# A change to a kernel

A Trainium2 kernel in raw Bass. Each change is traced through the code before it is run; then its result is given, and at the end why.

## The inputs

From the reference program:

~~~python
kernel_name = 'mk_adaln_d1_jaxref_r8_2d99ca'
_drawn_inputs = setup_inputs
def setup_inputs(seed: int=0):
    np.random.seed(seed)
    _w = jnp.asarray
    def _L0_attn_setup():
        import jax, jax.numpy as jnp
        import numpy as np
        B, S, D = (2, 256, 128)
        H = 16
        DK = 128
        DV = 128
        EPS = 1e-05
        key = jax.random.key(seed)
        k1, k2, k3, k4 = jax.random.split(key, 4)
        x = jax.random.normal(k1, (B, S, D), dtype=jnp.float32)
        Wq = jax.random.normal(k2, (DK, D), dtype=jnp.float32) * 0.02
        Wk = jax.random.normal(k3, (DK, D), dtype=jnp.float32) * 0.02
        Wv = jax.random.normal(k4, (DV, D), dtype=jnp.float32) * 0.02
        return {'x': x, 'Wq': Wq, 'Wk': Wk, 'Wv': Wv}
    _L0_attn_in = _L0_attn_setup()
    def _L0_ffn_setup():
        import jax, jax.numpy as jnp
        import numpy as np
        B, S, D, H, E, K = (2, 256, 128, 256, 8, 2)
        key = jax.random.key(seed)
        ks = jax.random.split(key, 8)
        s_in = 1.0 / np.sqrt(D)
        s_hid = 1.0 / np.sqrt(H)
        return {'x': jax.random.normal(ks[0], (B, S, D), dtype=jnp.float32), 'w1': jax.random.normal(ks[1], (E, D, H), dtype=jnp.float32) * s_in, 'b1': jax.random.normal(ks[2], (E, H), dtype=jnp.float32) * 0.01, 'w2': jax.random.normal(ks[3], (E, D, H), dtype=jnp.float32) * s_in, 'b2': jax.random.normal(ks[4], (E, H), dtype=jnp.float32) * 0.01, 'w3': jax.random.normal(ks[5], (E, H, D), dtype=jnp.float32) * s_hid, 'b3': jax.random.normal(ks[6], (E, D), dtype=jnp.float32) * 0.01, 'gate_w': jax.random.normal(ks[7], (D, E), dtype=jnp.float32) * s_in}
    _L0_ffn_in = _L0_ffn_setup()
    _L0_c = _w((lambda *s: np.random.randn(*s).astype(np.float32) * 0.05)(16, 128))
    _L0_wmod = _w((lambda *s: np.random.randn(*s).astype(np.float32) * 0.05)(128, 6 * 128) * 128 ** (-0.5))
    _d = {'L0_attn_x': _L0_attn_in['x'], 'L0_attn_Wq': _L0_attn_in['Wq'], 'L0_attn_Wk': _L0_attn_in['Wk'], 'L0_attn_Wv': _L0_attn_in['Wv'], 'L0_ffn_w1': _L0_ffn_in['w1'], 'L0_ffn_b1': _L0_ffn_in['b1'], 'L0_ffn_w2': _L0_ffn_in['w2'], 'L0_ffn_b2': _L0_ffn_in['b2'], 'L0_ffn_w3': _L0_ffn_in['w3'], 'L0_ffn_b3': _L0_ffn_in['b3'], 'L0_ffn_gate_w': _L0_ffn_in['gate_w'], 'L0_c': _L0_c, 'L0_wmod': _L0_wmod}
    _x0 = _d['L0_attn_x']
    _d['L0_attn_x'] = jax.random.normal(jax.random.fold_in(jax.random.key(seed), 1), (16, 512, 128), dtype=_x0.dtype)
    del _x0
    return _d
def setup_inputs(seed=0):
    import zlib
    import numpy as np
    out = dict(_drawn_inputs(seed))
    spreads = {}
    factors = {'L0_attn_Wq': 8.0,
     'L0_attn_Wk': 8.0,
     'L0_attn_Wv': 8.0,
     'L0_ffn_b1': 50.381,
     'L0_ffn_b2': 53.035,
     'L0_ffn_b3': 30.673}
    for name, (base, spread) in spreads.items():
        noise = np.random.default_rng([zlib.crc32(name.encode()), seed]).standard_normal(out[name].shape)
        drawn = base * np.exp(spread * noise) if base else spread * noise
        out[name] = jnp.asarray(drawn.astype(out[name].dtype))
    for name, factor in factors.items():
        out[name] = (out[name] * factor).astype(out[name].dtype)
    return out
~~~

## The kernel

This version passes the check below. Parts that the changes do not touch are left out, as marked.

~~~python
from contextlib import ExitStack
import numpy as np
import concourse.bass as bass
from concourse import mybir
F32 = mybir.dt.float32
BF16 = mybir.dt.bfloat16
F32R = mybir.dt.float32r
U32 = mybir.dt.uint32
I32 = mybir.dt.int32
ALU = mybir.AluOpType
ACT = mybir.ActivationFunctionType
AX_X = mybir.AxisListType.X
P = 128
NB, S, D = 16, 512, 128
HEADS, DK = 16, 8
G = D // DK
TOK = S // HEADS
PARTS = 3
ROWS = PARTS * PARTS * DK
MROW = 96
QUADS = 16
STEPS = 4 * QUADS
LAG = 9
RELAYS_AHEAD = [(r, half) for r in range(10, QUADS) for half in range(1 + r % 2)]
RELAYS_LATE = [(r, half) for r in range(5) for half in range(1 + r % 2)]
TT = S // P
E, HID = 8, 256
HC = HID // P
EPS = 1e-5
DMA = 16
def misc_uses(b):
    uses = [
        (1, "max_rows", b - 1, 3), (2, "x_turn", b + 1, 0), (3, "q", b + 1, 0), (4, "mean", b - 2, 0),
        (5, "max_rows", b, 0), (6, "k", b + 1, 0), (7, "v", b + 1, 0), (8, "var", b - 2, 0),
        (9, "max_rows", b, 1), (11, "z_turn", b - 2, 0), (13, "max_rows", b, 2),
    ]
    return [u for u in uses if 0 <= u[2] < NB]
# ... lines 38 to 42 left out
MISC = misc_table()
MISC_PER_STAGE = len(misc_uses(5))
def misc_index(what, b, g=0):
    if isinstance(b, int):
        return MISC[(what, b, g)]
    return (b - 5) * MISC_PER_STAGE + MISC[(what, 5, g)]
def build(nc, x, wqT, wkT, wvT, w1, b1T, w2, b2T, w3, b3, gate_w, cT, wmod, out):
    ctx = ExitStack()
    with ctx:
        def sb(name, shape, dt=F32):
            return ctx.enter_context(nc.sbuf_tensor(name, shape, dt))
        def sem(name):
            return ctx.enter_context(nc.semaphore(name))
        def dram(name, shape, dt=F32):
            return nc.dram_tensor(name, shape, dt, kind="Internal").ap()
        q_dram = dram("q_dram", [PARTS, DK, G, S], BF16)
        k_dram = dram("k_dram", [PARTS, DK, G, S], BF16)
        v_dram = dram("v_dram", [S, D])
        h_dram = dram("h_dram", [NB, D, S])
        o_dram = dram("o_dram", [2, DK + 1, G, S])
# ... lines 63 to 73 left out
        w1_sb = sb("w1_sb", [P, E, HID])
        w2_sb = sb("w2_sb", [P, E, HID])
# ... lines 76 to 84 left out
        mod_abs = sb("mod_abs", [P, 2, NB])
        mod_sign = sb("mod_sign", [P, 2, NB])
        gb_rows = sb("gb_rows", [NB, D])
        k_land = sb("k_land", [P, G, S], BF16)
        v_land = sb("v_land", [P, HEADS * 4, DK])
        Vt = sb("Vt", [P, 2, HEADS * 4, 2 * DK])
        probs = sb("probs", [P, 8, S])
# ... lines 92 to 104 left out
        q_parts = sb("q_parts", [P, PARTS, S], BF16)
        k_parts = sb("k_parts", [P, PARTS, S], BF16)
# ... lines 107 to 144 left out
        pick = sb("pick", [P, 2, TT, E])
        w_dense = [sb(f"w_dense{i}", [P, TT, 32]) for i in range(2)]
        w_rows = [sb(f"w_rows{i}", [P, P]) for i in range(2)]
        with ExitStack() as attention:
            def sb_attention(name, shape):
                return attention.enter_context(nc.sbuf_tensor(name, shape, BF16))
            Qt0 = sb_attention("Qt0", [P, HEADS, S])
            Kt0 = sb_attention("Kt0", [P, HEADS, S])
            q_land = sb_attention("q_land", [P, G, S])
            Qt = [Qt0, sb_attention("Qt1", [P, HEADS, S])]
            Kt = [Kt0, sb_attention("Kt1", [P, HEADS, S])]
        hidden = [sb(f"hidden{i}", [P, S])[:] for i in range(4)]
        gate_act = sb("gate_act", [P, HC, S])
        acc = sb("acc", [P, 2, TT, D])
        x2 = sb("x2", [P, 2, TT, D])
        y_out = sb("y_out", [P, 2, TT, D])
        h2T = [sb(f"h2T{i}", [P, S])[:] for i in range(2)]
        f_norm = sb("f_norm", [P, TT, D])
        h_parts = [[sb(f"h_part{i}{j}", [P, S], F32R)[:] for j in range(2)] for i in range(2)]
        w1_parts = sb("w1_parts", [P, 2, E, HID], F32R)
        w2_parts = sb("w2_parts", [P, 2, E, HID], F32R)
        bank = [ctx.enter_context(nc.psum_tensor(f"bank{i}", [P, S], F32)) for i in range(8)]
        score_a = bank[0:3]
        score_b = bank[3:6]
        pv_bank = bank[6]
        misc = bank[7]
        misc_bf = misc[:].bitcast(BF16)
        def end_bank(b):
            return pv_bank if isinstance(b, int) and b == NB - 1 else misc
        def front_bank(b):
            return score_a[0] if isinstance(b, int) and b == 0 else misc
# ... lines 176 to 178 left out
        s_expert_w = sem("s_expert_w")
        s_const = sem("s_const")
        s_clear = sem("s_clear")
        s_c_silu = sem("s_c_silu")
        s_mod_mm = sem("s_mod_mm")
        s_mod_chain = sem("s_mod_chain")
        s_mod = sem("s_mod")
# ... lines 186 to 193 left out
        s_x_ve = sem("s_x_ve")
        s_x_rstd = sem("s_x_rstd")
# ... lines 196 to 199 left out
        s_split_k = [sem(f"s_split_k{i}") for i in range(4)]
        s_q_stored = sem("s_q_stored")
        s_k_stored = sem("s_k_stored")
        s_v_stored = sem("s_v_stored")
        s_q_landed = sem("s_q_landed")
        s_k_landed = sem("s_k_landed")
        s_q_relaid = sem("s_q_relaid")
        s_k_relaid = sem("s_k_relaid")
        s_v_relaid = sem("s_v_relaid")
        s_v_loaded = sem("s_v_loaded")
        s_a = sem("s_a")
# ... lines 211 to 213 left out
        s_b = sem("s_b")
# ... lines 215 to 230 left out
        s_y_rstd = sem("s_y_rstd")
# ... lines 232 to 235 left out
        s_w_first = sem("s_w_first")
        s_w_rest = sem("s_w_rest")
# ... lines 238 to 263 left out
        def over_stages(eng, stage):
            stage(0, 0)
            stage(1, 1)
            with eng.Fori(1, NB // 2 - 1, 1) as i:
                stage(2 * i, 0)
                stage(2 * i + 1, 1)
            for b in range(NB - 2, NB + 1):
                stage(b, b % 2)
        def b_is(b, n):
            return isinstance(b, int) and b == n
        def has(b, first, last):
            return not isinstance(b, int) or first <= b <= last
        def later(b, n=1):
            return not isinstance(b, int) or b >= n
        N_CONST = 11
        def wait_apart(eng, semaphore, value):
            if isinstance(value, bass.RuntimeValue):
                value = eng.to_reg(value)
            eng.wait_ge(s_const, N_CONST)
            eng.wait_ge(semaphore, value)
        def split(eng, src, rest, parts, done, k):
            eng.tensor_copy(parts[:, 0], src).then_inc(done[0], 1)
            eng.wait_ge(done[0], k + 1)
            eng.tensor_tensor(rest, src, parts[:, 0], ALU.subtract).then_inc(done[1], 1)
            wait_apart(eng, done[1], k + 1)
            eng.tensor_copy(parts[:, 1], rest).then_inc(done[2], 1)
            eng.wait_ge(done[2], k + 1)
            eng.tensor_tensor(parts[:, 2], rest, parts[:, 1], ALU.subtract).then_inc(done[3], 1)
        def relay_k(eng, par, g):
            eng.tensor_copy(
                Kt[par][:].rearrange("p n q -> p (n q)").bitcast(I32)
                .rearrange("p (n g s) -> p n g s", n=HEADS, g=G)[:, 4 * g:4 * g + 4],
                k_land[:].rearrange("p g s -> p (g s)").bitcast(I32)
                .rearrange("p (g n s) -> p n g s", n=HEADS, g=G)[:, 4 * g:4 * g + 4]).then_inc(s_k_relaid, 1)
        @block.sync
        def _(sp):
            for dst, src in (
# ... lines 301 to 304 left out
            def x_load(b):
                if later(b):
                    wait_apart(sp, s_x_norm, TT * b)
                sp.dma_start(x_in[:], x[b].rearrange("(t p) c -> p t c", p=P)).then_inc(s_x_in, DMA)
            def front_store(b, what):
                if what == "x_turn":
                    wait_apart(sp, s_misc_read, misc_index("x_turn", b) + 1)
                    sp.dma_start(h_dram[b], hT[:]).then_inc(s_h_stored, DMA)
                if what == "q":
                    sp.wait_ge(s_split_q[3], b + 1)
                    for i in range(PARTS):
                        sp.dma_start(q_dram[i].rearrange("d g s -> g d s"), q_parts[:, i]).then_inc(s_q_stored, DMA)
                if what == "k":
                    sp.wait_ge(s_split_k[3], b + 1)
                    for i in range(PARTS):
                        sp.dma_start(k_dram[i].rearrange("d g s -> g d s"), k_parts[:, i]).then_inc(s_k_stored, DMA)
                if what == "v":
                    sp.wait_ge(s_misc_read, misc_index("v", b) + 1)
                    sp.dma_start(v_dram.rearrange("(t p) c -> p t c", p=P), v_f[:]).then_inc(s_v_stored, DMA)
            def q_load(b):
                if later(b):
                    wait_apart(sp, s_q_relaid, HEADS * b)
                sp.wait_ge(s_q_stored, (b + 1) * PARTS * DMA)
                for i in range(PARTS):
                    row = i * PARTS * DK
                    sp.dma_start(q_land[row:row + PARTS * DK],
                                 q_dram[i:i + 1].rearrange("i d g s -> i d (g s)").broadcast_to([PARTS, DK, G * S]))\
                        .then_inc(s_q_landed, DMA)
            def k_load(b):
                if later(b):
                    wait_apart(sp, s_k_relaid, 4 * b)
                sp.wait_ge(s_k_stored, (b + 1) * PARTS * DMA)
                for i in range(PARTS):
                    row = i * PARTS * DK
                    sp.dma_start(k_land[row:row + PARTS * DK], k_dram.rearrange("j d g s -> (j d) g s"))\
                        .then_inc(s_k_landed, DMA)
            def v_load(b):
                if later(b):
                    wait_apart(sp, s_v_relaid, b)
                sp.wait_ge(s_v_stored, (b + 1) * DMA)
                for g in range(4):
                    sp.dma_start(
                        v_land[32 * g:32 * g + TOK].rearrange("p (n i) d -> p n (i d)", n=HEADS),
                        v_dram.rearrange("(n p) (g w) -> g p n w", p=TOK, g=4)[g]).then_inc(s_v_loaded, DMA)
            def max_move(b, par, g):
                sp.wait_ge(s_misc_read, misc_index("max_rows", b, g) + 1)
                for i in range(PARTS):
                    sp.dma_start(Qt[par][MROW + i:MROW + i + 1, 4 * g:4 * g + 4]
                                 .rearrange("o h (c p) -> o (h c) p", p=P), max_rows[16 * i:16 * i + 16])\
                        .then_inc(s_max_moved, DMA)
            def o_store(b, par, g):
                sp.wait_ge(s_o, 4 * b + g + 1)
                for h in range(4):
                    sp.dma_start(
                        o_dram[par, :, :, P * g + TOK * h:P * g + TOK * h + TOK],
                        o_sb[32 * h:32 * h + DK + 1, g % 2, :].rearrange("d (g s) -> d g s", s=TOK))\
                        .then_inc(s_o_stored[g % 2], DMA)
# ... lines 362 to 391 left out
            def stage(b, par):
# ... lines 393 to 409 left out
                    o_store(b - 1, 1 - par, 2)
                if has(b, 0, NB - 2):
                    front_store(b + 1, "q")
                    q_load(b + 1)
                    front_store(b + 1, "v")
                if has(b, 0, NB - 1):
                    max_move(b, par, 1)
                if has(b, 0, NB - 2):
                    front_store(b + 1, "k")
                    k_load(b + 1)
                if has(b, 1, NB):
                    o_store(b - 1, 1 - par, 3)
                if has(b, 0, NB - 2):
# ... lines 423 to 443 left out
            for t in range(TT):
                sp.dma_start(b3_sb[32 * t:32 * t + E, t], b3).then_inc(s_expert_w, DMA)
            sp.wait_ge(s_gb, 1)
            sp.dma_start(gb_dram, gb_rows[:]).then_inc(s_gb_dram, DMA)
            sp.wait_ge(s_gb_dram, DMA)
            front_store(0, "x_turn")
            x_load(1)
            sp.wait_ge(s_clear, 4)
            front_store(0, "q")
            front_store(0, "k")
            q_load(0)
            k_load(0)
            front_store(0, "v")
            v_load(0)
            over_stages(sp, stage)
            def f_store(b, par):
                wait_apart(sp, s_fin, b + 1)
                sp.dma_start(out[b].rearrange("(t p) c -> p t c", p=P), y_out[:, par]).then_inc(s_out[par], DMA)
            x_back_load(NB - 1)
            x2_store(NB - 1)
# ... lines 464 to 473 left out
        def _(pool):
# ... lines 475 to 488 left out
            def split_q(b):
                wait_apart(pool, s_misc_read, misc_index("q", b) + 1)
                if later(b):
                    wait_apart(pool, s_q_stored, b * PARTS * DMA)
                split(pool, q_f[:], q_rest[:], q_parts, s_split_q, b)
# ... lines 494 to 498 left out
            def split_max(b, g):
                gg = 4 * b + g
                pool.wait_ge(s_max, (gg + 1) * 16)
                if g or later(b):
                    pb, pg = (b, g - 1) if g else (b - 1, 3)
                    wait_apart(pool, s_misc_full, misc_index("max_rows", pb, pg) + 1)
                split(pool, neg_max[:, g % 2], max_rest[:], max_parts, s_split_max, gg)
            def keys(b, par, g):
                wait_apart(pool, s_k_landed, (b + 1) * PARTS * DMA)
                if g == 0 and later(b, 2):
                    wait_apart(pool, s_b, (b - 1) * STEPS)
                relay_k(pool, par, g)
            def relay_v(b, par):
                wait_apart(pool, s_v_loaded, (b + 1) * 4 * DMA)
                if later(b, 2):
                    wait_apart(pool, s_pv, (b - 1) * QUADS)
                pool.tensor_copy(Vt[:, par, :, 0:DK], v_land[:]).then_inc(s_v_relaid, 1)
            def x_power(b):
                pool.wait_ge(s_x_ve, b + 1)
                pool.tensor_tensor(x_rstd[:], x_ve[:], neg_half[:], ALU.pow).then_inc(s_x_rstd, 1)
            def y_power(b):
                pool.wait_ge(s_misc_read, misc_index("var", b) + 1)
                pool.tensor_tensor(y_rstd[:], y_ve[:], neg_half[:, 0:1], ALU.pow).then_inc(s_y_rstd, 1)
            def add_h(b):
                pool.wait_ge(s_back, (b + 1) * 3 * DMA)
                pool.tensor_tensor(attn[:], num[:], den_inv[:], ALU.mult).then_inc(s_attn, 1)
                pool.wait_ge(s_attn, b + 1)
                if later(b):
                    pool.wait_ge(s_z, b)
                pool.tensor_tensor(y[:], attn[:], h_back[:], ALU.add).then_inc(s_y, 1)
            def f_power(b):
                pool.wait_ge(s_f_ve, b + 1)
                pool.tensor_tensor(f_rstd[:], f_ve[:], neg_half[:], ALU.pow).then_inc(s_f_rstd, 1)
            def stage(b, par):
# ... lines 533 to 538 left out
                if has(b, 2, NB + 1):
                    add_h(b - 2)
                if has(b, 0, NB - 1):
                    keys(b, par, 2)
                    keys(b, par, 3)
                    split_max(b, 0)
                if has(b, 0, NB - 2):
                    split_q(b + 1)
# ... lines 547 to 550 left out
                    split_k(b + 1)
                if has(b, 2, NB + 1):
                    y_power(b - 2)
                if has(b, 0, NB - 1):
                    split_max(b, 2)
                if has(b, 0, NB - 2):
                    keys(b + 1, 1 - par, 0)
                    keys(b + 1, 1 - par, 1)
            x_power(0)
            pool.wait_ge(s_split_k[3], 1)
            pool.wait_ge(s_split_q[3], 1)
            pool.wait_ge(s_k_relaid, 2)
            over_stages(pool, stage)
            add_h(NB - 1)
            f_power(1)
            y_power(NB - 1)
            with pool.Fori(2, NB, 1) as b:
                f_power(b)
        @block.vector
        def _(dve):
            def clear(t):
                dve.memset(t[:].rearrange("p g s -> p (g s)").bitcast(I32), 0).then_inc(s_clear, 1)
            clear(q_land)
            link_count = [0]
            def link(ins):
                link_count[0] += 1
                ins.then_inc(s_mod_chain, 1)
                dve.wait_ge(s_mod_chain, link_count[0])
# ... lines 579 to 590 left out
            def aggregate(st, mv, ve, k, s_st, s_mv, s_ve):
                wait_apart(dve, s_st, TT * (k + 1))
                for t in range(TT):
                    dve.bn_aggr(mv[:, t], st[:, t]).then_inc(s_mv, 1)
                dve.wait_ge(s_mv, TT * (k + 1))
                dve.tensor_scalar(ve[:], mv[:, :, 1], EPS, None, ALU.add).then_inc(s_ve, 1)
# ... lines 597 to 604 left out
            def front_stats(b, tiles):
                if tiles[0] == 0:
                    dve.wait_ge(s_x_in, (b + 1) * DMA)
                for t in tiles:
                    dve.bn_stats(x_stats[:, t], x_in[:, t]).then_inc(s_x_stats, 1)
            def front_norm(b, tiles):
                if tiles[0] == 0:
                    dve.wait_ge(s_x_rstd, b + 1)
                    shift_of(x_mv, x_rstd, x_shift, b, s_x_shift)
                    if later(b):
                        dve.wait_ge(s_misc_full, misc_index("x_turn", b - 1) + 1)
                normalise(x_in, x_norm, x_rstd, x_shift, tiles, s_x_norm)
# ... lines 617 to 709 left out
            def stage(b, par):
                for r in range(QUADS):
                    if has(b, 0, NB - 2):
                        if r == 0:
                            aggregate(x_stats, x_mv, x_ve, b + 1, s_x_stats, s_x_mv, s_x_ve)
                        if r in (1, 2):
                            front_norm(b + 1, range(2 * r - 2, 2 * r))
                    if r in (13, 15) and has(b, 0, NB - 3):
                        front_stats(b + 2, range(r - 13, r - 11))
                    if has(b, 2, NB + 1):
                        if r == 3:
                            end_stats(b - 2)
                        if r == 5:
                            end_dev(b - 2)
                        if r == 9:
                            end_var(b - 2)
                        if r == 11:
                            end_z(b - 2)
                        if r == 12:
                            end_x2(b - 2)
                    if has(b, 0, NB - 1):
                        maxima(b, r)
                    if r == 14 and has(b, 1, NB - 1):
                        end_inv(b - 1)
                    if b_is(b, NB) and 1 <= r <= E:
                        f_piece(0, 0, r - 1)
            front_stats(0, range(TT))
            aggregate(x_stats, x_mv, x_ve, 0, s_x_stats, s_x_mv, s_x_ve)
            front_norm(0, range(TT))
            clear(k_land)
            dve.memset(pv_bank[:], 0.0).then_inc(s_clear, 1)
            dve.wait_ge(s_clear, 2)
            dve.memset(k_land[MROW:MROW + PARTS], 1.0).then_inc(s_clear, 1)
            dve.wait_ge(s_misc_read, misc_index("q", 0) + 1)
            split(dve, q_f[:], q_rest[:], q_parts, s_split_q, 0)
            dve.wait_ge(s_misc_read, misc_index("k", 0) + 1)
            split(dve, k_f[:], k_rest[:], k_parts, s_split_k, 0)
            front_stats(1, range(TT))
            dve.wait_ge(s_k_landed, PARTS * DMA)
            relay_k(dve, 0, 0)
            relay_k(dve, 0, 1)
            over_stages(dve, stage)
            for e in range(0, E, 2):
                for k, (w, parts) in enumerate(((w1_sb, w1_parts), (w2_sb, w2_parts))):
                    dve.wait_ge(s_w_first, e + k + 1)
                    dve.tensor_tensor(parts[:, 1, e:e + 2], w[:, e:e + 2], parts[:, 0, e:e + 2].bitcast(F32),
                                      ALU.subtract).then_inc(s_w_rest, 1)
            def expert(b, par, e):
                for c in range(HC):
                    u = (b * E + e) * HC + c
                    slot = HC * (e % 2) + c
                    dve.wait_ge(s_act, u + 1)
                    if e >= 2 or later(b):
                        dve.wait_ge(s_down, b * E + e - 1)
                    dve.scalar_tensor_tensor(hidden[slot], up_bank[2 * c + 1][:], b2_sb[:, c, e:e + 1],
                                             gate_act[:, c], ALU.add, ALU.mult).then_inc(s_hid, 1)
# ... lines 766 to 786 left out
            def end_piece(e):
                steps = {0: end_inv, 2: end_stats, 4: end_dev, 6: end_var, 7: end_z, E: end_x2}
                if e in steps:
                    steps[e](NB - 1)
            def f_batch(b, par, ahead):
                for e in range(E):
                    expert(b, par, e)
                    if e:
                        add_expert(b, par, e - 1)
                    if b_is(b, 0):
                        end_piece(e)
                    if ahead:
                        f_piece(b + 1, 1 - par, e)
                add_expert(b, par, E - 1)
                finish(b, par)
                if b_is(b, 0):
                    end_piece(E)
# ... lines 804 to 811 left out
        def _(act):
# ... lines 813 to 815 left out
            def evacuate(what, b, g=0):
                act.wait_ge(s_misc_full, misc_index(what, b, g) + 1)
                if what == "x_turn":
                    if later(b):
                        act.wait_ge(s_h_stored, b * DMA)
                    ins = act.activation(hT[:], misc[:], ACT.Identity, bias=mod[:, 0, bass.ds(b, 1)],
                                         scale=mod[:, 1, bass.ds(b, 1)])
                if what == "q":
                    if later(b):
                        act.wait_ge(s_split_q[1], b)
                    ins = act.activation(q_f[:], misc[:], ACT.Copy)
                if what == "k":
                    if later(b):
                        act.wait_ge(s_split_k[1], b)
                    ins = act.activation(k_f[:], misc[:], ACT.Copy)
                if what == "v":
                    if later(b):
                        act.wait_ge(s_v_stored, b * DMA)
                    ins = act.activation(v_f[:].rearrange("p t c -> p (t c)"), misc[:], ACT.Copy)
                if what == "max_rows":
                    if g or later(b):
                        act.wait_ge(s_max_moved, (4 * b + g) * PARTS * DMA)
                    ins = act.activation(max_rows[:], misc_bf[0:PARTS * 16, 0:P], ACT.Copy)
                ins.then_inc(s_misc_read, 1)
            def exps(b, j, middle):
                if j >= 2 or later(b):
                    act.wait_ge(s_pv, b * QUADS + j - 1)
                for h in range(4):
                    n = b * STEPS + 4 * j + h
                    act.wait_ge(s_b, n + 1)
                    act.activation(probs[:, 4 * (j % 2) + h], score_b[(4 * j + h) % 3][:], ACT.Exp).then_inc(s_exp, 1)
                    if h == 1:
                        middle()
            def relay_q(b, par, n):
                act.wait_ge(s_q_landed, (b + 1) * PARTS * DMA)
                if n == 0 and later(b, 2):
                    act.wait_ge(s_b, (b - 1) * STEPS)
                act.activation(Qt[par][:, n].rearrange("p (g s) -> p g s", g=G),
                               q_land[:, :, TOK * n:TOK * n + TOK], ACT.Copy).then_inc(s_q_relaid, 1)
            def copy_o(b, g):
                act.wait_ge(s_pv, b * QUADS + 4 * g + 4)
                if g >= 2 or later(b):
                    act.wait_ge(s_o_stored[g % 2], (2 * b + g // 2) * 4 * DMA)
                act.activation(o_sb[:, g % 2], pv_bank[:], ACT.Copy).then_inc(s_o, 1)
            def f_piece(b, par, e):
                if e == 2:
                    act.wait_ge(s_f_full, 4 * b + 1)
                    act.activation(h2T[par], front_bank(b)[:], ACT.Identity, bias=mod[:, 3, bass.ds(b, 1)],
                                   scale=mod[:, 4, bass.ds(b, 1)])
                    act.activation(h_parts[par][0], front_bank(b)[:], ACT.Identity, bias=mod[:, 3, bass.ds(b, 1)],
                                   scale=mod[:, 4, bass.ds(b, 1)]).then_inc(s_f_read, 1)
                if e == 4:
                    act.wait_ge(s_gap, b + 1)
                    if later(b):
                        act.wait_ge(s_score, 2 * b)
                    act.activation(top_tanh[:], top_gap[:], ACT.Tanh, scale=0.5).then_inc(s_tanh, 1)
                if e == 5:
                    act.wait_ge(s_f_full, 4 * b + 3)
                    act.activation(w_rows[par][:], front_bank(b)[:, 0:P], ACT.Copy).then_inc(s_f_read, 1)
            def stage(b, par):
                def relay(r, half):
                    if (r, half) in RELAYS_LATE and has(b, 0, NB - 1):
                        relay_q(b, par, len(RELAYS_AHEAD) + RELAYS_LATE.index((r, half)))
                    if (r, half) in RELAYS_AHEAD and has(b, 0, NB - 2):
                        relay_q(b + 1, 1 - par, RELAYS_AHEAD.index((r, half)))
                for r in range(QUADS):
                    middle = lambda: relay(r, 0)
                    if r < LAG and has(b, 1, NB):
                        exps(b - 1, r + QUADS - LAG, middle)
                    elif r >= LAG and has(b, 0, NB - 1):
                        exps(b, r - LAG, middle)
                    else:
                        middle()
                    if r <= LAG and (r + QUADS - LAG) % 4 == 0 and has(b, 1, NB):
                        copy_o(b - 1, (r + QUADS - LAG) // 4 - 1)
                    if r == LAG + 4 and has(b, 0, NB - 1):
                        copy_o(b, 0)
                    for q, what, db, g in misc_uses(5):
                        if q == r and what in ("x_turn", "q", "k", "v", "max_rows"):
                            if has(b, max(0, 5 - db), NB - 1 + 5 - db):
                                evacuate(what, b + (db - 5), g)
                    relay(r, 1)
                    if b_is(b, NB) and 1 <= r <= E:
                        f_piece(0, 0, r - 1)
            for what in ("x_turn", "q", "k", "v"):
                evacuate(what, 0)
            for k in range(len(RELAYS_AHEAD)):
                relay_q(0, 0, k)
            over_stages(act, stage)
            act.wait_ge(s_expert_w, (4 + HC + TT) * DMA)
            act.wait_ge(s_b, NB * STEPS)
            for e in range(0, E, 2):
                for w, parts in ((w1_sb, w1_parts), (w2_sb, w2_parts)):
                    act.activation(parts[:, 0, e:e + 2], w[:, e:e + 2], ACT.Copy).then_inc(s_w_first, 1)
            def expert(b, par, e):
                for c in range(HC):
                    u = (b * E + e) * HC + c
                    act.wait_ge(s_up, u + 1)
                    if e or later(b):
                        act.wait_ge(s_hid, u - 1)
                    act.activation(gate_act[:, c], up_bank[2 * c][:], ACT.Silu, bias=b1_sb[:, c, e:e + 1])\
                        .then_inc(s_act, 1)
            def f_batch(b, par, ahead):
                for e in range(E):
                    expert(b, par, e)
                    if ahead:
                        f_piece(b + 1, 1 - par, e)
# ... lines 923 to 930 left out
        def _(pe):
# ... lines 932 to 974 left out
            def pass_a(b, par, r, h):
                n, c = 4 * (r // 4) + h, r % 4
                m = b * STEPS + 4 * r + h
                if r % 4 == 0 and h == 0:
                    pe.wait_ge(s_q_relaid, HEADS * b + r + 4)
                    pe.wait_ge(s_k_relaid, 4 * b + r // 4 + 1)
                s = 4 * r + h
                if s >= 3:
                    pe.wait_ge(s_max, m - 2)
                elif s == 0 and later(b):
                    pe.wait_ge(s_max, m)
                pe.matmul(score_a[s % 3][:], Qt[par][:, n, P * c:P * c + P], Kt[par][:, n],
                          start=True, stop=True).then_inc(s_a, 1)
# ... lines 988 to 1039 left out
            def stage(b, par):
                for r in range(QUADS):
                    for h in range(4):
                        if has(b, 0, NB - 1):
                            pass_a(b, par, r, h)
                        if r < LAG and has(b, 1, NB):
                            pass_b(b - 1, 1 - par, r + QUADS - LAG, h)
                        if r >= LAG and has(b, 0, NB - 1):
                            pass_b(b, par, r - LAG, h)
                    if r <= LAG and has(b, 1, NB):
                        values(b - 1, 1 - par, r + QUADS - LAG - 1)
                    if r > LAG and has(b, 0, NB - 1):
                        values(b, par, r - LAG - 1)
                    for q, what, db, g in misc_uses(5):
                        if q == r and has(b, max(0, 5 - db), NB - 1 + 5 - db):
                            fill(what, b + (db - 5), g)
                    if b_is(b, NB) and 1 <= r <= E:
                        f_piece(0, 0, r - 1)
# ... lines 1058 to 1060 left out
            def expert(b, par, e):
                if e == 0:
                    pe.wait_ge(s_h_rest, b + 1)
                for c in range(HC):
                    u = (b * E + e) * HC + c
                    if e or later(b):
                        pe.wait_ge(s_hid, u - 1)
                    for k, w in enumerate((w1_parts, w2_parts)):
                        for i, j in ((0, 0), (0, 1), (1, 0)):
                            ins = pe.matmul(up_bank[2 * c + k][:], w[:, i, e, P * c:P * c + P], h_parts[par][j],
                                            start=(i + j == 0), stop=(i == 1))
                    ins.then_inc(s_up, 1)
            def down(b, par, e):
                w = b * E + e
                pe.wait_ge(s_hid, HC * (w + 1))
                if e >= 2 or later(b):
                    pe.wait_ge(s_acc, w - 1)
                for t in range(TT):
                    for c in range(HC):
                        ins = pe.matmul(down_bank[e % 2][:, P * t:P * t + P],
                                        hidden[HC * (e % 2) + c][:, P * t:P * t + P], w3_sb[:, e, c],
                                        start=(c == 0), stop=(c == HC - 1))
                ins.then_inc(s_down, 1)
            def end_piece(e):
                if e == 3:
                    pe.wait_ge(s_o, 4 * NB)
                    fill("mean", NB - 1)
                if e == 5:
                    fill("var", NB - 1)
                if e == E:
                    fill("z_turn", NB - 1)
            def f_batch(b, par, ahead):
                for e in range(E):
                    if b_is(b, 0) and e % 2 == 0:
                        pe.wait_ge(s_w_rest, e + 2)
                    expert(b, par, e)
                    if e:
                        down(b, par, e - 1)
                    if b_is(b, 0):
                        end_piece(e)
                    if ahead:
                        f_piece(b + 1, 1 - par, e)
                down(b, par, E - 1)
                if b_is(b, 0):
                    end_piece(E)
            pe.wait_ge(s_expert_w, (4 + HC + TT) * DMA)
            pe.wait_ge(s_exp, NB * STEPS)
            pe.wait_ge(s_f_read, 4)
            f_batch(0, 0, True)
            f_batch(1, 1, True)
# ... lines 1111 to 1115 left out
def kernel(**inputs):
# ... lines 1117 to 1128 left out
    args = {n[3:]: nc.dram_tensor(n, v.shape, F32, kind="ExternalInput").ap() for n, v in laid.items()}
    args["out"] = nc.dram_tensor("out", (NB, S, D), F32, kind="ExternalOutput").ap()
# ... lines 1131 to 1133 left out
~~~

## The check

Each version is built for the chip and then run in the instruction-level simulator with its race detector on. The run must end, and the outputs must be finite and agree with the reference within bounds. A version can fail by a data race, a semaphore race, a deadlock, NaN or inf, wrong values, a read of memory that it has not written, or a refusal by the build. The simulator fills memory that was never written with NaN and refuses most reads of bytes that still belong to an earlier tile.

## Change 1, to the kernel above

~~~diff
--- before.py
+++ after.py
@@ -21,12 +21,11 @@
 QUADS = 16
 STEPS = 4 * QUADS
 LAG = 9
-RELAYS_AHEAD = [(r, half) for r in range(10, QUADS) for half in range(1 + r % 2)]
-RELAYS_LATE = [(r, half) for r in range(5) for half in range(1 + r % 2)]
 TT = S // P
 E, HID = 8, 256
 HC = HID // P
 EPS = 1e-5
+TWO_ONES = 0x3F803F80
 DMA = 16
 def misc_uses(b):
     uses = [
@@ -55,8 +54,8 @@
             return ctx.enter_context(nc.semaphore(name))
         def dram(name, shape, dt=F32):
             return nc.dram_tensor(name, shape, dt, kind="Internal").ap()
-        q_dram = dram("q_dram", [PARTS, DK, G, S], BF16)
-        k_dram = dram("k_dram", [PARTS, DK, G, S], BF16)
+        q_dram = dram("q_dram", [PARTS, DK, HEADS, G, TOK], BF16)
+        k_dram = dram("k_dram", [PARTS, DK, HEADS, G, TOK], BF16)
         v_dram = dram("v_dram", [S, D])
         h_dram = dram("h_dram", [NB, D, S])
         o_dram = dram("o_dram", [2, DK + 1, G, S])
@@ -85,7 +84,6 @@
         mod_abs = sb("mod_abs", [P, 2, NB])
         mod_sign = sb("mod_sign", [P, 2, NB])
         gb_rows = sb("gb_rows", [NB, D])
-        k_land = sb("k_land", [P, G, S], BF16)
         v_land = sb("v_land", [P, HEADS * 4, DK])
         Vt = sb("Vt", [P, 2, HEADS * 4, 2 * DK])
         probs = sb("probs", [P, 8, S])
@@ -145,24 +143,23 @@
         pick = sb("pick", [P, 2, TT, E])
         w_dense = [sb(f"w_dense{i}", [P, TT, 32]) for i in range(2)]
         w_rows = [sb(f"w_rows{i}", [P, P]) for i in range(2)]
+        w1_parts = sb("w1_parts", [P, 2, E, HID], F32R)
+        w2_parts = sb("w2_parts", [P, 2, E, HID], F32R)
         with ExitStack() as attention:
             def sb_attention(name, shape):
                 return attention.enter_context(nc.sbuf_tensor(name, shape, BF16))
             Qt0 = sb_attention("Qt0", [P, HEADS, S])
             Kt0 = sb_attention("Kt0", [P, HEADS, S])
-            q_land = sb_attention("q_land", [P, G, S])
             Qt = [Qt0, sb_attention("Qt1", [P, HEADS, S])]
             Kt = [Kt0, sb_attention("Kt1", [P, HEADS, S])]
         hidden = [sb(f"hidden{i}", [P, S])[:] for i in range(4)]
         gate_act = sb("gate_act", [P, HC, S])
         acc = sb("acc", [P, 2, TT, D])
         x2 = sb("x2", [P, 2, TT, D])
-        y_out = sb("y_out", [P, 2, TT, D])
         h2T = [sb(f"h2T{i}", [P, S])[:] for i in range(2)]
         f_norm = sb("f_norm", [P, TT, D])
         h_parts = [[sb(f"h_part{i}{j}", [P, S], F32R)[:] for j in range(2)] for i in range(2)]
-        w1_parts = sb("w1_parts", [P, 2, E, HID], F32R)
-        w2_parts = sb("w2_parts", [P, 2, E, HID], F32R)
+        y_out = sb("y_out", [P, 2, TT, D])
         bank = [ctx.enter_context(nc.psum_tensor(f"bank{i}", [P, S], F32)) for i in range(8)]
         score_a = bank[0:3]
         score_b = bank[3:6]
@@ -179,6 +176,8 @@
         s_expert_w = sem("s_expert_w")
         s_const = sem("s_const")
         s_clear = sem("s_clear")
+        s_max_clear = sem("s_max_clear")
+        s_clear_odd = sem("s_clear_odd")
         s_c_silu = sem("s_c_silu")
         s_mod_mm = sem("s_mod_mm")
         s_mod_chain = sem("s_mod_chain")
@@ -203,8 +202,6 @@
         s_v_stored = sem("s_v_stored")
         s_q_landed = sem("s_q_landed")
         s_k_landed = sem("s_k_landed")
-        s_q_relaid = sem("s_q_relaid")
-        s_k_relaid = sem("s_k_relaid")
         s_v_relaid = sem("s_v_relaid")
         s_v_loaded = sem("s_v_loaded")
         s_a = sem("s_a")
@@ -289,12 +286,14 @@
             eng.tensor_copy(parts[:, 1], rest).then_inc(done[2], 1)
             eng.wait_ge(done[2], k + 1)
             eng.tensor_tensor(parts[:, 2], rest, parts[:, 1], ALU.subtract).then_inc(done[3], 1)
-        def relay_k(eng, par, g):
-            eng.tensor_copy(
-                Kt[par][:].rearrange("p n q -> p (n q)").bitcast(I32)
-                .rearrange("p (n g s) -> p n g s", n=HEADS, g=G)[:, 4 * g:4 * g + 4],
-                k_land[:].rearrange("p g s -> p (g s)").bitcast(I32)
-                .rearrange("p (g n s) -> p n g s", n=HEADS, g=G)[:, 4 * g:4 * g + 4]).then_inc(s_k_relaid, 1)
+        def rows(operand, first, count):
+            return operand[first:first + count].rearrange("p n q -> p (n q)").bitcast(I32)
+        def set_rows(eng, par, done):
+            eng.memset(rows(Kt[par], 64, P - 64), 0).then_inc(done, 1)
+            eng.wait_ge(done, 1)
+            eng.memset(rows(Kt[par], MROW, PARTS), TWO_ONES).then_inc(done, 1)
+            eng.wait_ge(done, 2)
+            eng.memset(rows(Qt[par], 64, P - 64), 0).then_inc(done, 1)
         @block.sync
         def _(sp):
             for dst, src in (
@@ -313,31 +312,31 @@
                 if what == "q":
                     sp.wait_ge(s_split_q[3], b + 1)
                     for i in range(PARTS):
-                        sp.dma_start(q_dram[i].rearrange("d g s -> g d s"), q_parts[:, i]).then_inc(s_q_stored, DMA)
+                        sp.dma_start(q_dram[i].rearrange("d n g s -> g d n s"),
+                                     q_parts[:, i].rearrange("c (n s) -> c n s", s=TOK)).then_inc(s_q_stored, DMA)
                 if what == "k":
                     sp.wait_ge(s_split_k[3], b + 1)
                     for i in range(PARTS):
-                        sp.dma_start(k_dram[i].rearrange("d g s -> g d s"), k_parts[:, i]).then_inc(s_k_stored, DMA)
+                        sp.dma_start(k_dram[i].rearrange("d n g s -> g d n s"),
+                                     k_parts[:, i].rearrange("c (n s) -> c n s", s=TOK)).then_inc(s_k_stored, DMA)
                 if what == "v":
                     sp.wait_ge(s_misc_read, misc_index("v", b) + 1)
                     sp.dma_start(v_dram.rearrange("(t p) c -> p t c", p=P), v_f[:]).then_inc(s_v_stored, DMA)
-            def q_load(b):
-                if later(b):
-                    wait_apart(sp, s_q_relaid, HEADS * b)
+            def q_load(b, par):
+                if later(b, 2):
+                    wait_apart(sp, s_b, (b - 1) * STEPS)
                 sp.wait_ge(s_q_stored, (b + 1) * PARTS * DMA)
                 for i in range(PARTS):
                     row = i * PARTS * DK
-                    sp.dma_start(q_land[row:row + PARTS * DK],
-                                 q_dram[i:i + 1].rearrange("i d g s -> i d (g s)").broadcast_to([PARTS, DK, G * S]))\
-                        .then_inc(s_q_landed, DMA)
-            def k_load(b):
-                if later(b):
-                    wait_apart(sp, s_k_relaid, 4 * b)
+                    sp.dma_start(Qt[par][row:row + PARTS * DK].rearrange("r n q -> r (n q)"),
+                                 q_dram[i:i + 1].rearrange("i d n g s -> i d (n g s)")
+                                 .broadcast_to([PARTS, DK, HEADS * S])).then_inc(s_q_landed, DMA)
+            def k_load(b, par):
                 sp.wait_ge(s_k_stored, (b + 1) * PARTS * DMA)
                 for i in range(PARTS):
                     row = i * PARTS * DK
-                    sp.dma_start(k_land[row:row + PARTS * DK], k_dram.rearrange("j d g s -> (j d) g s"))\
-                        .then_inc(s_k_landed, DMA)
+                    sp.dma_start(Kt[par][row:row + PARTS * DK].rearrange("r n q -> r (n q)"),
+                                 k_dram.rearrange("j d n g s -> (j d) (n g s)")).then_inc(s_k_landed, DMA)
             def v_load(b):
                 if later(b):
                     wait_apart(sp, s_v_relaid, b)
@@ -410,13 +409,13 @@
                     o_store(b - 1, 1 - par, 2)
                 if has(b, 0, NB - 2):
                     front_store(b + 1, "q")
-                    q_load(b + 1)
+                    q_load(b + 1, 1 - par)
                     front_store(b + 1, "v")
                 if has(b, 0, NB - 1):
                     max_move(b, par, 1)
                 if has(b, 0, NB - 2):
                     front_store(b + 1, "k")
-                    k_load(b + 1)
+                    k_load(b + 1, 1 - par)
                 if has(b, 1, NB):
                     o_store(b - 1, 1 - par, 3)
                 if has(b, 0, NB - 2):
@@ -449,10 +448,11 @@
             front_store(0, "x_turn")
             x_load(1)
             sp.wait_ge(s_clear, 4)
+            sp.wait_ge(s_clear_odd, 3)
             front_store(0, "q")
             front_store(0, "k")
-            q_load(0)
-            k_load(0)
+            q_load(0, 0)
+            k_load(0, 0)
             front_store(0, "v")
             v_load(0)
             over_stages(sp, stage)
@@ -503,16 +503,18 @@
                     pb, pg = (b, g - 1) if g else (b - 1, 3)
                     wait_apart(pool, s_misc_full, misc_index("max_rows", pb, pg) + 1)
                 split(pool, neg_max[:, g % 2], max_rest[:], max_parts, s_split_max, gg)
-            def keys(b, par, g):
-                wait_apart(pool, s_k_landed, (b + 1) * PARTS * DMA)
-                if g == 0 and later(b, 2):
-                    wait_apart(pool, s_b, (b - 1) * STEPS)
-                relay_k(pool, par, g)
             def relay_v(b, par):
                 wait_apart(pool, s_v_loaded, (b + 1) * 4 * DMA)
                 if later(b, 2):
                     wait_apart(pool, s_pv, (b - 1) * QUADS)
                 pool.tensor_copy(Vt[:, par, :, 0:DK], v_land[:]).then_inc(s_v_relaid, 1)
+            def clear_max(b, par):
+                wait_apart(pool, s_split_k[3], b + 1)
+                if later(b, 3):
+                    pool.wait_ge(s_y_rstd, b - 2)
+                wait_apart(pool, s_b, (b - 1) * STEPS)
+                pool.memset(rows(Qt[par], MROW, PARTS), 0).then_inc(s_max_clear, 1)
+                wait_apart(pool, s_max_clear, b - 1)
             def x_power(b):
                 pool.wait_ge(s_x_ve, b + 1)
                 pool.tensor_tensor(x_rstd[:], x_ve[:], neg_half[:], ALU.pow).then_inc(s_x_rstd, 1)
@@ -539,8 +541,6 @@
                 if has(b, 2, NB + 1):
                     add_h(b - 2)
                 if has(b, 0, NB - 1):
-                    keys(b, par, 2)
-                    keys(b, par, 3)
                     split_max(b, 0)
                 if has(b, 0, NB - 2):
                     split_q(b + 1)
@@ -551,15 +551,16 @@
                     split_k(b + 1)
                 if has(b, 2, NB + 1):
                     y_power(b - 2)
+                if has(b, 1, NB - 2):
+                    clear_max(b + 1, 1 - par)
                 if has(b, 0, NB - 1):
                     split_max(b, 2)
-                if has(b, 0, NB - 2):
-                    keys(b + 1, 1 - par, 0)
-                    keys(b + 1, 1 - par, 1)
             x_power(0)
+            pool.wait_ge(s_x_rstd, 1)
+            set_rows(pool, 1, s_clear_odd)
+            pool.wait_ge(s_clear_odd, 3)
             pool.wait_ge(s_split_k[3], 1)
             pool.wait_ge(s_split_q[3], 1)
-            pool.wait_ge(s_k_relaid, 2)
             over_stages(pool, stage)
             add_h(NB - 1)
             f_power(1)
@@ -568,9 +569,8 @@
                 f_power(b)
         @block.vector
         def _(dve):
-            def clear(t):
-                dve.memset(t[:].rearrange("p g s -> p (g s)").bitcast(I32), 0).then_inc(s_clear, 1)
-            clear(q_land)
+            set_rows(dve, 0, s_clear)
+            dve.memset(pv_bank[:], 0.0).then_inc(s_clear, 1)
             link_count = [0]
             def link(ins):
                 link_count[0] += 1
@@ -736,24 +736,15 @@
             front_stats(0, range(TT))
             aggregate(x_stats, x_mv, x_ve, 0, s_x_stats, s_x_mv, s_x_ve)
             front_norm(0, range(TT))
-            clear(k_land)
-            dve.memset(pv_bank[:], 0.0).then_inc(s_clear, 1)
-            dve.wait_ge(s_clear, 2)
-            dve.memset(k_land[MROW:MROW + PARTS], 1.0).then_inc(s_clear, 1)
             dve.wait_ge(s_misc_read, misc_index("q", 0) + 1)
             split(dve, q_f[:], q_rest[:], q_parts, s_split_q, 0)
             dve.wait_ge(s_misc_read, misc_index("k", 0) + 1)
             split(dve, k_f[:], k_rest[:], k_parts, s_split_k, 0)
             front_stats(1, range(TT))
-            dve.wait_ge(s_k_landed, PARTS * DMA)
-            relay_k(dve, 0, 0)
-            relay_k(dve, 0, 1)
+            for k, (w, parts) in enumerate(((w1_sb, w1_parts), (w2_sb, w2_parts))):
+                dve.wait_ge(s_w_first, k + 1)
+                dve.tensor_tensor(parts[:, 1], w[:], parts[:, 0].bitcast(F32), ALU.subtract).then_inc(s_w_rest, 1)
             over_stages(dve, stage)
-            for e in range(0, E, 2):
-                for k, (w, parts) in enumerate(((w1_sb, w1_parts), (w2_sb, w2_parts))):
-                    dve.wait_ge(s_w_first, e + k + 1)
-                    dve.tensor_tensor(parts[:, 1, e:e + 2], w[:, e:e + 2], parts[:, 0, e:e + 2].bitcast(F32),
-                                      ALU.subtract).then_inc(s_w_rest, 1)
             def expert(b, par, e):
                 for c in range(HC):
                     u = (b * E + e) * HC + c
@@ -837,21 +828,13 @@
                         act.wait_ge(s_max_moved, (4 * b + g) * PARTS * DMA)
                     ins = act.activation(max_rows[:], misc_bf[0:PARTS * 16, 0:P], ACT.Copy)
                 ins.then_inc(s_misc_read, 1)
-            def exps(b, j, middle):
+            def exps(b, j):
                 if j >= 2 or later(b):
                     act.wait_ge(s_pv, b * QUADS + j - 1)
                 for h in range(4):
                     n = b * STEPS + 4 * j + h
                     act.wait_ge(s_b, n + 1)
                     act.activation(probs[:, 4 * (j % 2) + h], score_b[(4 * j + h) % 3][:], ACT.Exp).then_inc(s_exp, 1)
-                    if h == 1:
-                        middle()
-            def relay_q(b, par, n):
-                act.wait_ge(s_q_landed, (b + 1) * PARTS * DMA)
-                if n == 0 and later(b, 2):
-                    act.wait_ge(s_b, (b - 1) * STEPS)
-                act.activation(Qt[par][:, n].rearrange("p (g s) -> p g s", g=G),
-                               q_land[:, :, TOK * n:TOK * n + TOK], ACT.Copy).then_inc(s_q_relaid, 1)
             def copy_o(b, g):
                 act.wait_ge(s_pv, b * QUADS + 4 * g + 4)
                 if g >= 2 or later(b):
@@ -873,19 +856,11 @@
                     act.wait_ge(s_f_full, 4 * b + 3)
                     act.activation(w_rows[par][:], front_bank(b)[:, 0:P], ACT.Copy).then_inc(s_f_read, 1)
             def stage(b, par):
-                def relay(r, half):
-                    if (r, half) in RELAYS_LATE and has(b, 0, NB - 1):
-                        relay_q(b, par, len(RELAYS_AHEAD) + RELAYS_LATE.index((r, half)))
-                    if (r, half) in RELAYS_AHEAD and has(b, 0, NB - 2):
-                        relay_q(b + 1, 1 - par, RELAYS_AHEAD.index((r, half)))
                 for r in range(QUADS):
-                    middle = lambda: relay(r, 0)
                     if r < LAG and has(b, 1, NB):
-                        exps(b - 1, r + QUADS - LAG, middle)
+                        exps(b - 1, r + QUADS - LAG)
                     elif r >= LAG and has(b, 0, NB - 1):
-                        exps(b, r - LAG, middle)
-                    else:
-                        middle()
+                        exps(b, r - LAG)
                     if r <= LAG and (r + QUADS - LAG) % 4 == 0 and has(b, 1, NB):
                         copy_o(b - 1, (r + QUADS - LAG) // 4 - 1)
                     if r == LAG + 4 and has(b, 0, NB - 1):
@@ -894,19 +869,14 @@
                         if q == r and what in ("x_turn", "q", "k", "v", "max_rows"):
                             if has(b, max(0, 5 - db), NB - 1 + 5 - db):
                                 evacuate(what, b + (db - 5), g)
-                    relay(r, 1)
                     if b_is(b, NB) and 1 <= r <= E:
                         f_piece(0, 0, r - 1)
             for what in ("x_turn", "q", "k", "v"):
                 evacuate(what, 0)
-            for k in range(len(RELAYS_AHEAD)):
-                relay_q(0, 0, k)
+            act.wait_ge(s_expert_w, (4 + HC + TT) * DMA)
+            for w, parts in ((w1_sb, w1_parts), (w2_sb, w2_parts)):
+                act.activation(parts[:, 0], w[:], ACT.Copy).then_inc(s_w_first, 1)
             over_stages(act, stage)
-            act.wait_ge(s_expert_w, (4 + HC + TT) * DMA)
-            act.wait_ge(s_b, NB * STEPS)
-            for e in range(0, E, 2):
-                for w, parts in ((w1_sb, w1_parts), (w2_sb, w2_parts)):
-                    act.activation(parts[:, 0, e:e + 2], w[:, e:e + 2], ACT.Copy).then_inc(s_w_first, 1)
             def expert(b, par, e):
                 for c in range(HC):
                     u = (b * E + e) * HC + c
@@ -975,9 +945,11 @@
             def pass_a(b, par, r, h):
                 n, c = 4 * (r // 4) + h, r % 4
                 m = b * STEPS + 4 * r + h
-                if r % 4 == 0 and h == 0:
-                    pe.wait_ge(s_q_relaid, HEADS * b + r + 4)
-                    pe.wait_ge(s_k_relaid, 4 * b + r // 4 + 1)
+                if r + h == 0:
+                    if later(b, 2):
+                        pe.wait_ge(s_max_clear, b - 1)
+                    pe.wait_ge(s_q_landed, (b + 1) * PARTS * DMA)
+                    pe.wait_ge(s_k_landed, (b + 1) * PARTS * DMA)
                 s = 4 * r + h
                 if s >= 3:
                     pe.wait_ge(s_max, m - 2)
@@ -1091,8 +1063,6 @@
                     fill("z_turn", NB - 1)
             def f_batch(b, par, ahead):
                 for e in range(E):
-                    if b_is(b, 0) and e % 2 == 0:
-                        pe.wait_ge(s_w_rest, e + 2)
                     expert(b, par, e)
                     if e:
                         down(b, par, e - 1)
@@ -1104,6 +1074,7 @@
                 if b_is(b, 0):
                     end_piece(E)
             pe.wait_ge(s_expert_w, (4 + HC + TT) * DMA)
+            pe.wait_ge(s_w_rest, 2)
             pe.wait_ge(s_exp, NB * STEPS)
             pe.wait_ge(s_f_read, 4)
             f_batch(0, 0, True)
~~~

### Trace

1. The diff in order.
 - Relay lists removed; `TWO_ONES = 0x3F803F80` added.
 - `q_dram`, `k_dram` become [3, 8, 16 heads, 16 g, 32].
 - `k_land` and `q_land` removed. `w1_parts`, `w2_parts` move before the attention buffers; `y_out` moves after `h_parts`.
 - `s_max_clear`, `s_clear_odd` added; `s_q_relaid`, `s_k_relaid` removed.
 - `relay_k` becomes `rows` and `set_rows`.
 - Stores of q and k use the new layout. `q_load`, `k_load` write `Qt[par]`, `Kt[par]` directly.
 - Prologue of sync waits `s_clear_odd` 3.
 - Pool: `keys` removed, `clear_max` and `set_rows(pool, 1, ...)` added.
 - Vector: `set_rows(dve, 0, s_clear)`, early weight remainders.
 - Scalar: `relay_q` removed, weights copied early.
 - Tensor: `pass_a` waits `s_max_clear`, `s_q_landed`, `s_k_landed`; `s_w_rest` 2 is awaited once.

2. Space. Removed per partition: `k_land` 16·512·2 = 16384 B and `q_land` 16384 B. The two weight-part tensors take 2·8·256·4 = 16384 B each and leave the reused region. Peak attention part before: 16384 + 5·16384 = 98304. After: 2·16384 + 4·16384 = 98304. The reuse group after attention is 38 KiB, below the 64 KiB of attention. The peak is unchanged.

3. Reused bytes. The order is now Qt0 0–16K, Kt0 16–32K, Qt1 32–48K, Kt1 48–64K. `hidden` 0–8, `gate_act` 8–12, `acc` 12–16, `x2` 16–20, `h2T` 20–24, `f_norm` 24–26, `h_parts` 26–34, `y_out` 34–38. Before the change 32–38K was `q_land`; now `h_parts[1][1]` and `y_out` lie on Qt1, which batch 15 reads through stage 16. Can they be written too early? Stage 16 calls only `f_piece(0, 0, r - 1)`, parity 0, so `h_parts[0]` at 26–30K on Kt0, last read by batch 14. `f_piece(1, 1, e)` runs in `f_batch` after `expert(0, 0, e)`, whose `s_act` follows `s_up`, which follows `pe.wait_ge(s_exp, NB * STEPS)`. All pass-b matmuls are done by then. `finish` comes later still. The bodies of `f_piece` and `finish` are left out, but the placement of the calls orders them.

4. Weight parts no longer share bytes with attention, so dropping `act.wait_ge(s_b, NB * STEPS)` costs nothing there; ACT's own `exps` waits reach that count anyway. ACT waits `s_expert_w` (4+2+4)·16 = 160 before `over_stages`. The last four of these DMAs, into `b3_sb`, are printed ahead of `over_stages` on sync; the other six are in lines not shown. DVE waits `s_w_first` 1 and 2, then increments `s_w_rest` twice; PE waits 2. Counts match.

5. Constant rows. `rows` views 8192 bf16 as 4096 int32. Does `TWO_ONES` survive an fp32 immediate? 0x3F803F80 = 0x7F007F · 128, a 23-bit number times a power of two, so it is exact, and each half is bf16 1.0. Starts 64 and 96 are quadrant starts. DVE: Kt zero (1), wait 1, ones (2), wait 2, Qt zero (3), `pv_bank` (4). Pool reaches 3. Sync waits 4 and 3 before any load, so rows 64–71 are overwritten by data only after the clear. Rows 0–71 come from DMA, 72–95 are zero, 96–98 special, 99–127 zero: nothing unwritten. A left-out PE line could wait on an intermediate `s_clear` value; printed lines show only sync's 4.

6. Layout. Old `Qt[par][:, n]` was (g s) from token 32n+s; old Kt was (n g s). The new store puts token 32n+s of channel 8g+d at [d, n, g, s], and the load flattens (n g s). The results agree. The store's destination iterates g, d, n, s = 16·8·16·32 = 65536 elements, the source 128·16·32 = 65536 in the same order. The innermost run is 64 B, 2048 runs, far under 65,535 per engine in the Trainium skill's DMA page. The destination has four unmergeable dims; whether the builder bounds that is not stated in the Trainium skill.

7. Overwriting Qt and Kt. `q_load(b+1, 1-par)` in stage b waits `s_b` ≥ b·64. Batch b-1's pass b ends with exactly b·64. For b+1=2: wait 64, batch 0 finished. For b+1=15: wait 896, batches 0–13 finished. `k_load` has no wait of its own; is it exposed? Sync executes `q_load(b+1)`'s wait earlier in the same stream, and pass-a matmuls precede them. The Trainium skill's tensor page states that matmuls complete in program order, so this closes.

8. DRAM reuse. Formerly relay waits stood between landing and the next store. Now store(b+1) waits `s_split_q[3]`, produced by Pool after `split_max(b, 0)`, which waits `s_max`, which needs pass a of batch b, which waits both landed semaphores at (b+1)·48. So loads of b finished reading. The left-out `split_k` body does not matter, since its call follows `split_max(b, 0)` too. The same chain shows that no later increment can meet `pass_a`'s landed waits.

9. Max rows. Pass a needs rows 96–98 of Qt zero. Batches 0 and 1 have the initial clears. For 2: `clear_max(2, 0)` in stage 1 waits `s_b` 64, memsets, count 1; PE waits b-1 = 1. For 15: wait 896, count 14, PE waits 14. The earlier `max_move` is done because pass b consumed it (its wait is in left-out `pass_b`); the next one needs `s_misc_read` from batch b's own maxima, after PE's `s_max_clear` wait. q DMAs write rows 0–71, disjoint from 96–98. The next clear follows `s_b` b·64, past PE's wait, so the counter is unambiguous.

10. Could the new waits hang? `s_b` = b·64 is reached at PE round 8 of stage b. Sync reaches `q_load(b+1)` after `o_store(b - 1, ..., 2)`, whose copy is at round 5, and before `max_move(b, par, 1)`, round 9. Pass b of b-1 depends on group 3's move at round 1. Pool's clear sits before `split_max(b, 2)`, needed only for round 13. `s_y_rstd` ≥ b-1 is supplied by `y_power(b - 2)` just before it. At the start, Pool's `set_rows` needs only `s_x_rstd`, and DVE's needs nothing. ACT's prologue wait depends on DMAs that sync issues ahead of `over_stages`. No cycle shows; the sync lines for `max_move(b, par, 0)` are left out.

11. Weighing. The riskiest access is the direct `q_load` into `Qt[par]`, closed by `wait_apart(sp, s_b, (b - 1) * STEPS)`, along with `y_out` on Qt1, closed by `pe.wait_ge(s_exp, NB * STEPS)`. What remains is the four-dim store at build. The printed lines show no fault, so a pass is expected.

Verdict before the run: it passes the check (chance of passing: 77 in 100).

### Result

The version passed the check.

## Why change 1 passed

A near version failed with a data race:

~~~text
RaceCondition: Serialization hazard (Pool instruction with Q7 core 4 writing SBUF partitions 64-79 then Pool instruction with Q7 core 0 writing SBUF partitions 64-79): the earlier instruction is Pool instruction #17 and engine Pool is only synchronized with Pool instructions through #16 when the current instruction issues; two Q7 cores both reading, or both writing, the same 16 SBUF partitions at the same time can corrupt data and hang the Pool engine (seen on trn2 hardware). Make the Pool engine wait for the earlier instruction's completion before it issues the current one.
Earlier instruction:
[cut]
~~~

From that version to this one (the hunks that bear on the fault; 2 others are left out):

~~~diff
--- before.py
+++ after.py
@@ -286,12 +287,12 @@
             eng.wait_ge(done[2], k + 1)
             eng.tensor_tensor(parts[:, 2], rest, parts[:, 1], ALU.subtract).then_inc(done[3], 1)
-        def clear_rows(eng, par, done):
-            def rows(t, first, count):
-                return t[par][first:first + count].rearrange("p n q -> p (n q)").bitcast(I32)
-            eng.memset(rows(Kt, 64, P - 64), 0).then_inc(done, 1)
+        def rows(operand, first, count):
+            return operand[first:first + count].rearrange("p n q -> p (n q)").bitcast(I32)
+        def set_rows(eng, par, done):
+            eng.memset(rows(Kt[par], 64, P - 64), 0).then_inc(done, 1)
             eng.wait_ge(done, 1)
-            eng.memset(rows(Kt, MROW, PARTS), TWO_ONES).then_inc(done, 1)
+            eng.memset(rows(Kt[par], MROW, PARTS), TWO_ONES).then_inc(done, 1)
             eng.wait_ge(done, 2)
-            eng.memset(rows(Qt, 64, P - 64), 0).then_inc(done, 1)
+            eng.memset(rows(Qt[par], 64, P - 64), 0).then_inc(done, 1)
         @block.sync
         def _(sp):
@@ -508,4 +509,11 @@
                     wait_apart(pool, s_pv, (b - 1) * QUADS)
                 pool.tensor_copy(Vt[:, par, :, 0:DK], v_land[:]).then_inc(s_v_relaid, 1)
+            def clear_max(b, par):
+                wait_apart(pool, s_split_k[3], b + 1)
+                if later(b, 3):
+                    pool.wait_ge(s_y_rstd, b - 2)
+                wait_apart(pool, s_b, (b - 1) * STEPS)
+                pool.memset(rows(Qt[par], MROW, PARTS), 0).then_inc(s_max_clear, 1)
+                wait_apart(pool, s_max_clear, b - 1)
             def x_power(b):
                 pool.wait_ge(s_x_ve, b + 1)
@@ -544,8 +552,12 @@
                 if has(b, 2, NB + 1):
                     y_power(b - 2)
+                if has(b, 1, NB - 2):
+                    clear_max(b + 1, 1 - par)
                 if has(b, 0, NB - 1):
                     split_max(b, 2)
             x_power(0)
-            clear_rows(pool, 1, s_clear_odd)
+            pool.wait_ge(s_x_rstd, 1)
+            set_rows(pool, 1, s_clear_odd)
+            pool.wait_ge(s_clear_odd, 3)
             pool.wait_ge(s_split_k[3], 1)
             pool.wait_ge(s_split_q[3], 1)
@@ -935,4 +947,6 @@
                 m = b * STEPS + 4 * r + h
                 if r + h == 0:
+                    if later(b, 2):
+                        pe.wait_ge(s_max_clear, b - 1)
                     pe.wait_ge(s_q_landed, (b + 1) * PARTS * DMA)
                     pe.wait_ge(s_k_landed, (b + 1) * PARTS * DMA)
~~~

The easiest place to break was the Pool prologue. `x_power(0)` writes `x_rstd` from partition 0, and `set_rows(pool, 1, s_clear_odd)` then writes `Kt[par]` from partition 64. Q7 cores count from an operand's start partition, so core 4 writes partitions 64-79 in the first instruction and core 0 in the second. Different buffers do not help. The message states the rule: Pool must wait for the earlier instruction's completion before issuing such a successor. The GPSIMD page agrees that consecutive Pool instructions are no barrier between cores.

The near version went straight from `x_power(0)` to `clear_rows(pool, 1, s_clear_odd)`. The message's pair, core 4 then core 0 on 64-79, fits this; instruction #17 is likely the `x_power(0)` operation, since the operands were cut. Here `pool.wait_ge(s_x_rstd, 1)` separates them. The waits for `done` at 1 and 2 cover the shift between starts 64 and 96, and `pool.wait_ge(s_clear_odd, 3)` covers the return to start 0.

`clear_max`, starting at 96, follows the same pattern: `s_split_k[3]` and `s_y_rstd` before, `s_max_clear` after. It also zeroes the old max rows before `pass_a`, which waits `s_max_clear`. The near version had no such clear; its effect on values is not run.

On a chip. No chip run of this version is shown, and a pass in the simulator leaves that open.

The trace in hindsight. Pass was forecast, but the trace never asked about the hazard that decides the near version: two Q7 cores on one 16-partition group. Step 10 treated the `s_x_rstd` and `s_y_rstd` waits only as possible hangs; step 5 checked the starts 64 and 96 only as quadrant starts. Steps 7 to 9 soundly close the direct loads, DRAM reuse and max-row clearing. On recount, one statement is false: step 6 calls the store's destination four unmergeable dims, but in `q_dram` d steps 8192 elements and n steps 512 over 16 heads, so d and n merge and three dims remain. This does not change the verdict. Steps 3, 4, 9 and 10 touched left-out lines and said so. The result settles for build and simulator the doubts over the store, the intermediate `s_clear` value and the unseen `max_move(b, par, 0)`.

To carry over. When a change adds a Pool instruction whose operand starts at another partition than its Pool neighbours, map the Q7 cores from each start and look for a completion wait before and after it, even when the buffers differ.
